# A change to a kernel

A Trainium2 kernel in Tile. Each change is traced through the code before it is run; then its result is given, and at the end why.

## The kernel

This version passes the check below.

~~~python
import math
from contextlib import ExitStack
import concourse.bass as bass
import concourse.tile as tile
from concourse import mybir
from concourse._compat import with_exitstack
from concourse.masks import make_identity
F32 = mybir.dt.float32
F32R = mybir.dt.float32r
AF = mybir.ActivationFunctionType
ALU = mybir.AluOpType
AX = mybir.AxisListType
P = 128
HD = 16
HP = 32
KS = 4 * HD
HG = 4
EPS_LN = 1e-5
EPS = 1e-6
Q_B = 128.0
ROPE_BASE = 10000.0
TWO_PI_HI = 6.28125
TWO_PI_LO = 2.0 * math.pi - 6.28125
ROUND = 1.5 * 2.0**23
SIN_MAX = 3.1415925
@with_exitstack
def xattn_ffn(
    ctx: ExitStack,
    tc: tile.TileContext,
    x: bass.AP,
    ctxT: bass.AP,
    pos: bass.AP,
    wq: bass.AP,
    wkv: bass.AP,
    wout: bass.AP,
    bout: bass.AP,
    wfcT: bass.AP,
    wprojT: bass.AP,
    out: bass.AP,
):
    nc = tc.nc
    B, S, D = x.shape
    C = ctxT.shape[1]
    F = wfcT.shape[1]
    NT = S // P
    NTT = B * NT
    KD, KC, KF = D // P, C // P, F // P
    NH = D // HD
    NG = NH // HG
    NS = 4
    NU = NT * HG // 2
    LEAD = 12
    FIRST = 10
    NES = 4
    VS = HD + 1
    FB = F // 512
    XH = 3
    RATE, RATE_END = 1.3, 1.1
    UB = 5
    PSUM = bass.MemoryType.PSUM
    const = ctx.enter_context(tc.tile_pool(name="const", bufs=1))
    big = ctx.enter_context(tc.tile_pool(name="big", bufs=1))
    small = ctx.enter_context(tc.tile_pool(name="small", bufs=4))
    dram = ctx.enter_context(tc.tile_pool(name="dram", bufs=1, space=bass.MemoryType.DRAM))
    x_sb = big.tile([P, NTT, D], F32, name="x_sb")
    wq_sb = big.tile([P, KD, D], F32, name="wq_sb", tag="w0")
    wkv_sb = big.tile([P, KC, 2 * D], F32, name="wkv_sb", tag="w1")
    wout_sb = big.tile([P, KD, D], F32, name="wout_sb")
    bout_sb = const.tile([P, D], F32, name="bout_sb")
    wfc_d = dram.tile([D, F], F32, name="wfc_d")
    wproj_d = dram.tile([F, D], F32, name="wproj_d")
    q_st, k_st = {}, {}
    q_d = [dram.tile([4 * D, S], F32, name=f"q_d{b}") for b in range(B)]
    k_d = [dram.tile([4 * D, S], F32, name=f"k_d{b}") for b in range(B)]
    av_d = [dram.tile([NG * P, S], F32, name=f"av_d{b}") for b in range(B)]
    rden_d = [dram.tile([NH, S], F32, name=f"rden_d{b}") for b in range(B)]
    trig_d = dram.tile([2, 2, HD // 2, B * S], F32, name="trig_d")
    attn = ExitStack()
    apool = attn.enter_context(tc.tile_pool(name="apool", bufs=2))
    ps_s = attn.enter_context(tc.tile_pool(name="ps_s", bufs=3, space=PSUM))
    ps_v = attn.enter_context(tc.tile_pool(name="ps_v", bufs=1, space=PSUM))
    ps_t = attn.enter_context(tc.tile_pool(name="ps_t", bufs=1, space=PSUM))
    ordered = {
        mybir.EngineType.PE,
        mybir.EngineType.DVE,
        mybir.EngineType.Activation,
        mybir.EngineType.SP,
        mybir.EngineType.Pool,
    }
    order = tc.manual_schedule(engines=ordered)
    order.__enter__()
    def load_x(b, t0=0, n=NT):
        nc.sync.dma_start(
            x_sb[:, b * NT + t0 : b * NT + t0 + n, :],
            x[b, t0 * P : (t0 + n) * P, :].rearrange("(t p) d -> p t d", p=P),
        )
    ctx_tiles = {}
    def load_ctx(b):
        ctx_tiles[b] = apool.tile([P, KC, S], F32, name=f"c_sb{b}", tag="c_sb", bufs=1)
        nc.sync.dma_start(ctx_tiles[b], ctxT[b].rearrange("(k p) s -> p k s", p=P))
    def load_columns(dst, w, c0, c1):
        nc.sync.dma_start(dst[:, :, c0:c1], w[:, c0:c1].rearrange("(k p) n -> p k n", p=P))
    TW = B * S // HD * 2
    trig_sb = apool.tile([P, 4, TW], F32, name="trig_sb", tag="es", bufs=NES)
    pos_sb = trig_sb[:, 0, :]
    load_x(0, 0, 1)
    for n in range(2):
        nc.scalar.dma_start(
            pos_sb[n * P // 2 : (n + 1) * P // 2, :],
            pos.rearrange("a (c w) -> a c w", w=TW)
            .unsqueeze(0)
            .to_broadcast([4, 2, B * S // TW, TW]),
        )
    for t in range(1, NT):
        load_x(0, t, 1)
    ctx_tiles[0] = apool.tile([P, KC, S], F32, name="c_sb0", tag="c_sb", bufs=1)
    nc.scalar.dma_start(ctx_tiles[0], ctxT[0].rearrange("(k p) s -> p k s", p=P))
    load_columns(wkv_sb, wkv, 0, P)
    load_columns(wq_sb, wq, 0, P)
    ident = const.tile([P, P], F32, name="ident")
    make_identity(nc, ident)
    ones = const.tile([P, P], F32, name="ones")
    nc.gpsimd.memset(ones, 1.0)
    mhalf = const.tile([P, NT], F32, name="mhalf")
    nc.gpsimd.memset(mhalf, -0.5)
    row = apool.tile([P, P], F32, name="row", tag="avs", bufs=1)
    r4 = row.rearrange("p (n i c) -> p n i c", n=2, i=4)
    for i in range(4):
        nc.gpsimd.memset(r4[:, :, i, :], ROPE_BASE ** (-i / 4.0))
    col = const.tile([P, 2], F32, name="col")
    nc.gpsimd.memset(col[0 : P // 2, 1:2], math.pi / 2)
    nc.gpsimd.memset(col[P // 2 : P, 1:2], 0.0)
    nc.vector.tensor_tensor(row, row, ident, ALU.mult)
    nc.vector.tensor_reduce(col[:, 0:1], row, AX.X, ALU.add)
    mparts = []
    for i in range(2):
        mp = apool.tile([P, NT, P], F32, name=f"mparts{i}", tag=f"mparts{i}", bufs=1)
        nc.gpsimd.memset(mp, 0.0)
        mparts.append(mp)
    sel_col = const.tile([P, 2], F32, name="sel_col")
    sel = const.tile([P, 2, P], F32R, name="sel")
    def make_sel():
        nc.vector.tensor_reduce(
            sel_col,
            ident.rearrange("p (h c) -> p h c", h=2)[:, :, 0:4].rearrange(
                "p h (l r) -> p r h l", r=2
            ),
            AX.XY,
            ALU.add,
        )
        for r in range(2):
            nc.vector.tensor_scalar(sel[:, r, :], ones, sel_col[:, r : r + 1], None, ALU.mult)
    VW = NH * VS + HD
    va = []
    for i in range(2):
        va_i = big.tile([P, NT, VW], F32, name=f"va{i}", tag=f"va{i}")
        nc.gpsimd.memset(va_i, 1.0)
        va.append(va_i)
    def rstd(var, scale, eps, n, name):
        r = small.tile([P, n], F32, name=name, tag=f"rstd{n}")
        nc.gpsimd.tensor_scalar(r, var, scale, eps, ALU.mult, ALU.add)
        nc.gpsimd.tensor_tensor(r, r, mhalf[:, :n], ALU.pow)
        return r
    trig = big.tile([P, 2, 2, S], F32, name="trig", tag="w5")
    def trig_tables():
        ang, turns, sines = (trig_sb[:, n, :] for n in range(1, 4))
        e = nc.vector
        e.tensor_scalar(ang, pos_sb, col[:, 0:1], col[:, 1:2], ALU.mult, ALU.add)
        e.tensor_scalar(turns, ang, 0.5 / math.pi, ROUND, ALU.mult, ALU.add)
        e.tensor_scalar(turns, turns, ROUND, None, ALU.subtract)
        for part in (TWO_PI_HI, TWO_PI_LO):
            e.scalar_tensor_tensor(ang, turns, -part, ang, ALU.mult, ALU.add)
        e.tensor_scalar(ang, ang, SIN_MAX, -SIN_MAX, ALU.min, ALU.max)
        half = P // 2
        nc.scalar.activation(sines, ang, AF.Sin)
        nc.scalar.activation(turns[half:, :], ang[half:, :], AF.Sin, scale=-1.0)
        for n, j, src in ((0, 0, sines), (0, 1, sines), (1, 0, turns), (1, 1, sines)):
            nc.sync.dma_start(
                trig_d[n, j].rearrange("r (c w) -> (r c) w", w=TW),
                src[n * half : (n + 1) * half, :],
            )
    def load_trig(b):
        for n in range(2):
            nc.sync.dma_start(
                trig[:, b % 2, n, :],
                trig_d[n]
                .rearrange("j r t -> (j r) t")[:, b * S : (b + 1) * S]
                .unsqueeze(0)
                .to_broadcast([P // HD, HD, S]),
            )
    later = {}, {}
    def put_off(k, f, end=0):
        later[end].setdefault(k, []).append(f)
    def run(k, end=0):
        for f in later[end].pop(k, []):
            f()
    def bank(name):
        if prologue[0]:
            return ps_s.tile([P, 2, S], F32, name=name, tag="s")[:, 0, :]
        return ps_t.tile([P, S], F32, name=name, tag="t")
    prologue = [True]
    norms = {}
    def norm1(b, t):
        if t == 0:
            norms[b] = [small.tile([P, NT, 2], F32, name=f"mv1_{b}", tag="mv1")]
        mv = norms[b][0]
        st = small.tile([P, 6], F32, name=f"st1_{b}_{t}", tag="st1")
        nc.vector.bn_stats(st, x_sb[:, b * NT + t, :])
        nc.vector.bn_aggr(mv[:, t, :], st)
        if t == NT - 1:
            norms[b].append(rstd(mv[:, :, 1], 1.0, EPS_LN, NT, f"r1_{b}"))
    xh, xT = {}, {}
    def normed(b, t):
        tt = b * NT + t
        mv, r = norms[b]
        xh[b, t] = apool.tile([P, D], F32, name=f"xh{tt}", tag="xh", bufs=XH)
        nc.vector.tensor_scalar(
            xh[b, t], x_sb[:, tt, :], mv[:, t, 0:1], r[:, t : t + 1], ALU.subtract, ALU.mult
        )
    def add_bias(b, t):
        nc.gpsimd.tensor_tensor(
            x_sb[:, b * NT + t, :], x_sb[:, b * NT + t, :], bout_sb, ALU.add
        )
    def product(p, w, x, start, stop):
        for j in range(P // HP):
            nc.tensor.matmul(
                p[j * HP : (j + 1) * HP, :],
                w[:, j * HP : (j + 1) * HP],
                x,
                start=start,
                stop=stop,
            )
    class Chore:
        def __init__(self, name, steps, step, post, cost=1.0, ready=0):
            self.name, self.steps, self.step, self.post = name, steps, step, post
            self.cost, self.ready, self.done = cost, ready, 0
        def go(self):
            if self.done == 0:
                self.p = bank(self.name)
            self.step(self.p, self.done)
            self.done += 1
            return self.done == self.steps
    def tokens(b, t, ready=0):
        def step(tp, _):
            if t == 0:
                xT[b] = big.tile([P, KD, S], F32, name=f"xT{b}", tag="w4")
            for k in range(KD):
                nc.tensor.transpose(
                    tp[:, k * P : (k + 1) * P], xh[b, t][:, k * P : (k + 1) * P], ident
                )
        def post(tp, k):
            put_off(
                k + 1,
                lambda: nc.scalar.copy(
                    xT[b][:, :, t * P : (t + 1) * P], tp.rearrange("p (k n) -> p k n", k=KD)
                ),
            )
            if b > 0 and t + XH < NT:
                put_off(k + 1, lambda: normed(b, t + XH), 1)
        return Chore(f"xtp{b}_{t}", 1, step, post, 0.7, ready)
    stored = set()
    SWAP = [(p // HD) * HD + (p + HD // 2) % HD for p in range(32)]
    def heads(b, n, what):
        name = f"{what}{b}_{n}"
        steps = KD if what == "q" else KC
        def step(p, k):
            src, w = (xT[b], wq_sb) if what == "q" else (ctx_tiles[b], wkv_sb)
            product(p, w[:, k, n * P : (n + 1) * P], src[:, k, :], k == 0, k == steps - 1)
        def post(p, k):
            e = nc.vector if prologue[0] else nc.gpsimd
            rot = apool.tile([P, S], F32, name=f"rot_{name}", tag="rot")
            oth = apool.tile([P, S], F32, name=f"oth_{name}", tag="oth")
            high = apool.tile([P, S], F32R, name=f"sh_{name}", tag="sh")
            low = apool.tile([P, S], F32, name=f"sl_{name}", tag="sl")
            dst = (q_d if what == "q" else k_d)[b][n * 4 * P : (n + 1) * 4 * P, :]
            rows = dst.rearrange("(p k) s -> k p s", k=4)
            def swap():
                nc.vector.stream_shuffle(oth, rot, SWAP)
                e.tensor_tensor(oth, oth, trig[:, b % 2, 1, :], ALU.mult)
                e.tensor_tensor(rot, rot, trig[:, b % 2, 0, :], ALU.mult)
                e.tensor_tensor(rot, rot, oth, ALU.add)
                if not prologue[0]:
                    e.tensor_copy(high, rot)
                    e.tensor_tensor(low, rot, high.bitcast(F32), ALU.subtract)
            def split():
                nc.scalar.copy(high, rot)
                e.tensor_tensor(low, rot, high.bitcast(F32), ALU.subtract)
            def store(part, blocks):
                for i in blocks:
                    nc.sync.dma_start(rows[i], part)
                if part is not high_f:
                    stored.add((b, n, what))
            high_f = high.bitcast(F32)
            hs, ls = ((0, 2), (1, 3)) if what == "q" else ((0, 1), (2, 3))
            put_off(k + 1, lambda: nc.scalar.copy(rot, p))
            put_off(k + 1, swap, 1)
            if prologue[0]:
                put_off(k + 1, split, 1)
            d = 1 if prologue[0] else 4
            put_off(k + d, lambda: store(high_f, hs), 1)
            put_off(k + d + (not prologue[0]), lambda: store(low, ls), 1)
        return Chore(f"{what}p{name}", steps, step, post)
    def values(b, t):
        def step(p, k):
            product(
                p,
                ctx_tiles[b][:, k, t * P : (t + 1) * P],
                wkv_sb[:, k, D : 2 * D],
                k == 0,
                k == KC - 1,
            )
        def post(p, k):
            put_off(
                k + 1,
                lambda: nc.scalar.copy(
                    va[b % 2][:, t, 0 : NH * VS].rearrange("p (h d) -> p h d", d=VS)[:, :, 0:HD],
                    p.rearrange("p (h d) -> p h d", d=HD),
                ),
            )
        return Chore(f"vp{b}_{t}", KC, step, post)
    def load_stacks(i):
        b, g = divmod(i, NG)
        r0 = g * HG * KS
        for n, st, d in (("k", k_st, k_d), ("q", q_st, q_d)):
            st[i] = big.tile([P, 2, S], F32R, name=f"{n}_st{i}", tag=f"{n}_st{i % NS}")
            nc.sync.dma_start(
                st[i].bitcast(F32),
                d[b][r0 : r0 + HG * KS, :].rearrange("(r p) s -> p r s", p=P),
            )
    half_rows = [slice(h * KS, (h + 1) * KS) for h in range(2)]
    mx = {}
    mrows = {}
    def logits(i, u):
        t, r = divmod(u, 2)
        lp = ps_s.tile([P, 2, S], F32, name=f"lp{i}_{u}", tag="s")
        for h, rows in enumerate(half_rows):
            nc.tensor.matmul(
                lp[:, h, :],
                q_st[i][rows, r, t * P : (t + 1) * P],
                k_st[i][rows, r, :],
                start=True,
                stop=True,
            )
        return lp
    def maxima(i, u, lp):
        t, r = divmod(u, 2)
        if u == 0:
            mx[i] = small.tile([P, NT, 2, 2], F32, name=f"mx{i}", tag="mx")
        nc.vector.tensor_reduce(mx[i][:, t, :, r], lp, AX.X, ALU.max, negate=True)
        if u == NU - 1:
            mp = mparts[i % 2].rearrange("p t (h c) -> p t h c", h=2)
            high = mp[:, :, :, 0:2]
            nc.vector.tensor_copy(high.bitcast(F32R), mx[i])
            nc.vector.tensor_tensor(
                mp[:, :, :, 2:4].bitcast(F32R), mx[i], high, ALU.subtract
            )
    def place_maxima(i):
        def step(tp, _):
            for t in range(NT):
                nc.tensor.transpose(tp[:, t * P : (t + 1) * P], mparts[i % 2][:, t, :], ident)
        def post(tp, k):
            mrows[i] = apool.tile([P, S], F32R, name=f"mrows{i}", tag="mrows")
            put_off(k + 1, lambda: nc.scalar.copy(mrows[i], tp))
        return Chore(f"mtp{i}", 1, step, post, 0.7)
    def exponentials(i, u):
        c, r = divmod(u, 2)
        sp = ps_s.tile([P, 2, S], F32, name=f"sp{i}_{u}", tag="s")
        for h, rows in enumerate(half_rows):
            nc.tensor.matmul(
                sp[:, h, :],
                k_st[i][rows, r, c * P : (c + 1) * P],
                q_st[i][rows, r, :],
                start=True,
                stop=False,
            )
        for h, rows in enumerate(half_rows):
            nc.tensor.matmul(
                sp[:, h, :], sel[rows, r, :], mrows[i][rows, :], start=False, stop=True
            )
        es = apool.tile([P, 2, S], F32, name=f"es{i}_{u}", tag="es", bufs=NES)
        nc.scalar.activation(es, sp, AF.Exp, scale=1.0 / math.sqrt(HD))
        return es
    def weigh(i, c, es, av):
        b, g = divmod(i, NG)
        for r in range(2):
            for h in range(2):
                j = 2 * r + h
                v0 = (g * HG + j) * VS
                nc.tensor.matmul(
                    av[j * HP : (j + 1) * HP, :],
                    va[b % 2][:, c, v0 : v0 + HP],
                    es[r][:, h, :],
                    start=c == 0,
                    stop=c == NT - 1,
                )
    aT = {}
    def attended(i, av, k):
        b, g = divmod(i, NG)
        n = g // 2
        avs = apool.tile([P, S], F32, name=f"avs{i}", tag="avs", bufs=1)
        nc.scalar.copy(avs, av)
        nc.sync.dma_start(av_d[b][g * P : (g + 1) * P, :], avs)
        if g == 0:
            aT[b] = big.tile([P, KD, S], F32, name=f"aT{b}", tag="aT", bufs=2)
        if g % 2 == 0:
            return
        rows = av_d[b][n * 2 * P : (n + 1) * 2 * P, :].rearrange("(h r) s -> h r s", r=HP)
        W = 2 * HG * S // P
        den = small.tile([P, W], F32, name=f"den{i}", tag="den", bufs=2)
        rec = rden_d[b][n * 2 * HG : (n + 1) * 2 * HG, :]
        def fetch():
            nc.sync.dma_start(den, rows[:, HD, :].rearrange("h (q w) -> h q w", w=W))
            nc.sync.dma_start(aT[b][:, n, :], rows[:, 0:HD, :])
        def invert():
            nc.vector.reciprocal(den, den)
            nc.sync.dma_start(rec.rearrange("h (q w) -> (h q) w", w=W), den)
        def spread():
            rb = big.tile([P, S], F32, name=f"rb{i}", tag="rb")
            nc.sync.dma_start(rb, rec.unsqueeze(1).to_broadcast([2 * HG, HD, S]))
            nc.gpsimd.tensor_tensor(aT[b][:, n, :], aT[b][:, n, :], rb, ALU.mult)
        put_off(k + 2, fetch, 1)
        put_off(k + 6, invert, 1)
        put_off(k + 7, spread, 1)
    def projected(b, t, ready=0):
        def step(p, k):
            product(
                p,
                aT[b][:, k, t * P : (t + 1) * P],
                wout_sb[:, k, :],
                k == 0,
                k == KD - 1,
            )
        tt = b * NT + t
        def post(p, k):
            put_off(
                k + 1, lambda: nc.vector.tensor_tensor(x_sb[:, tt, :], p, x_sb[:, tt, :], ALU.add)
            )
        return Chore(f"op{b}_{t}", KD, step, post, 1.0, ready)
    NW = F // P
    wsums = const.tile([P, 2 * NW], F32, name="wsums")
    gam_fc = const.tile([P, 3], F32, name="gam_fc")
    gam_pr = const.tile([P, 3], F32, name="gam_pr")
    def chunk(c):
        if c < NW:
            k, n = divmod(c, FB)
            rows, cols = slice(k * P, (k + 1) * P), slice(n * 512, (n + 1) * 512)
            return wfcT[rows, cols], wfc_d[rows, cols], gam_fc
        rows = slice((c - NW) * P, (c - NW + 1) * P)
        return wprojT[rows, :], wproj_d[rows, :], gam_pr
    def sum_chunk(c, k):
        w = apool.tile([P, D], F32, name=f"wm{c}", tag="wch", bufs=4)
        nc.sync.dma_start(w, chunk(c)[0])
        put_off(
            k + 4,
            lambda: nc.vector.tensor_reduce(
                wsums[:, c : c + 1], w, AX.X, ALU.add, apply_absolute_value=True
            ),
            1,
        )
    def sign_chunk(c, k):
        w = apool.tile([P, D], F32, name=f"ws{c}", tag="wch", bufs=4)
        src, dst, gam = chunk(c)
        nc.sync.dma_start(w, src)
        low = apool.tile([P, D], F32, name=f"low{c}", tag="low", bufs=1)
        def signs():
            nc.vector.scalar_tensor_tensor(w, w, gam[:, 1:2], low, ALU.is_gt, ALU.subtract)
        put_off(k + 2, lambda: nc.gpsimd.tensor_scalar(low, w, gam[:, 2:3], None, ALU.is_lt), 1)
        put_off(k + 5, signs, 1)
        put_off(k + 6, lambda: nc.sync.dma_start(dst, w), 1)
    def mean_abs(layer, gam):
        total = small.tile([P, 1], F32, name=f"total{layer}", tag="total")
        nc.vector.tensor_reduce(
            total, wsums[:, layer * NW : (layer + 1) * NW], AX.X, ALU.add
        )
        def step(gp, _):
            nc.tensor.matmul(gp[:, 0:1], ones, total, start=True, stop=True)
        def post(gp, k):
            def f():
                nc.vector.tensor_scalar(gam[:, 0:1], gp[:, 0:1], 1.0 / (F * D), None, ALU.mult)
                nc.vector.tensor_scalar(gam[:, 1:2], gam[:, 0:1], EPS, 0.5, ALU.add, ALU.mult)
                nc.vector.tensor_scalar(gam[:, 2:3], gam[:, 1:2], -1.0, None, ALU.mult)
            put_off(k + 1, f)
        return Chore(f"gp{layer}", 1, step, post, 0.3)
    wproj_sb = {}
    def load_second(i):
        for n in "kq":
            f = len(wproj_sb)
            w = big.tile([P, 2, D], F32R, name=f"wproj{f}", tag=f"{n}_st{i % NS}")
            nc.sync.dma_start(
                w.bitcast(F32),
                wproj_d[f * P : (f + 2) * P, :].rearrange("(k p) n -> p k n", p=P),
            )
            for k in range(2):
                wproj_sb[f + k] = w[:, k, :]
    mv1, f1, dT = {}, {}, {}
    def stats(i):
        st = small.tile([P, 6], F32, name=f"st2_{i}", tag="st2")
        mv1[i] = small.tile([P, 2], F32, name=f"mv2_{i}", tag="mv2")
        nc.vector.bn_stats(st, x_sb[:, i, :])
        nc.vector.bn_aggr(mv1[i], st)
        f1[i] = rstd(mv1[i][:, 1:2], 1.0 + EPS, EPS * EPS_LN, 1, f"r_a{i}")
    def prepare(i, pool, tag, bufs=2):
        d = pool.tile([P, D], F32, name=f"d{i}", tag=tag, bufs=bufs)
        nc.vector.tensor_scalar(
            d, x_sb[:, i, :], mv1[i][:, 0:1], f1[i], ALU.subtract, ALU.mult
        )
        return d
    def first_T(i, d, tp):
        b, t = divmod(i, NT)
        if t == 0:
            dT[b] = (
                big.tile([P, KD, S], F32R, name=f"dTh{b}", tag="aT", bufs=2),
                big.tile([P, KD, S], F32R, name=f"dTl{b}", tag=f"va{b % 2}"),
            )
        for k in range(KD):
            nc.tensor.transpose(tp[:, k, :], d[:, k * P : (k + 1) * P], ident)
        def split():
            high, low = (x[:, :, t * P : (t + 1) * P] for x in dT[b])
            nc.scalar.copy(high, tp)
            nc.vector.tensor_tensor(low, tp, high.bitcast(F32), ALU.subtract)
        return split
    def first_chore(t, ready):
        split = []
        def step(p, _):
            split.append(first_T(t, first_d.pop(t), p.rearrange("p (k n) -> p k n", k=KD)))
        return Chore(f"tp_d{t}", 1, step, lambda p, k: put_off(k + 1, split[0]), 0.7, ready)
    n_groups = B * NG
    n_units = n_groups * NU
    k0 = -1000
    def chore(c):
        nonlocal k0
        while not c.go():
            pass
        c.post(c.p, k0)
        k0 += 1
        run(k0)
        run(k0, 1)
    trig_tables()
    for t in range(NT):
        norm1(0, t)
    load_trig(0)
    load_columns(wkv_sb, wkv, D, 2 * D)
    load_columns(wkv_sb, wkv, P, D)
    load_columns(wq_sb, wq, P, D)
    for t in range(XH):
        normed(0, t)
    prologue[0] = False
    first_keys = heads(0, 0, "k")
    while not first_keys.go():
        pass
    prologue[0] = True
    for t in range(NT):
        chore(tokens(0, t))
        if t + XH < NT:
            normed(0, t + XH)
    first_keys.post(first_keys.p, k0)
    chore(heads(0, 0, "q"))
    load_stacks(0)
    load_stacks(1)
    for what in "kq":
        chore(heads(0, 1, what))
    make_sel()
    load_x(1)
    nc.sync.dma_start(bout_sb, bout.to_broadcast([P, D]))
    prologue[0] = False
    lps = {}
    fill = [values(0, t) for t in range(NT)]
    for n in range(FIRST + 1):
        k0 += 1
        run(k0)
        if n < FIRST:
            lps[n] = logits(*divmod(n, NU))
        if n > 0:
            maxima(*divmod(n - 1, NU), lps.pop(n - 1))
        run(k0, 1)
        if fill:
            if fill[0].go():
                fill[0].post(fill[0].p, k0)
                fill.pop(0)
        if n == NU + 1:
            c = place_maxima(0)
            c.go()
            c.post(c.p, k0)
    assert not fill
    nc.sync.dma_start(wout_sb, wout.rearrange("(k p) n -> p k n", p=P))
    k0 += 1
    for d in later:
        for k in sorted(d):
            d.setdefault(max(k - k0, 0), []).extend(d.pop(k))
    stream = []
    done = FIRST
    for s in range(n_units):
        stream.append(("s", s))
        lead = LEAD + 1 if s < n_units - 3 * NU else LEAD + 3
        for _ in range(2):
            if done < min(s + lead, n_units):
                stream.append(("l", done))
                done += 1
    bursts = [stream[j : j + 3] for j in range(0, len(stream), 3)]
    burst_of = {x: k for k, burst in enumerate(bursts) for x in burst}
    def when(i, u=0):
        return burst_of["s", i * NU + u]
    def prepared(b, ready):
        yield [tokens(b, t, ready) for t in range(NT)] + [
            heads(b, n, w) for n in range(2) for w in "kq"
        ] + [values(b, t) for t in range(NT)]
        yield [heads(b, 2, w) for w in "kq"]
        yield [heads(b, 3, w) for w in "kq"]
    def projections(b):
        return [projected(b, t, when((b + 1) * NG + 2, 4)) for t in range(NT)]
    queue = [heads(0, n, w) for n in (2, 3) for w in "kq"]
    queue += sum(prepared(1, when(2)), [])
    a, c2, c3 = prepared(2, when(NG))
    op = projections(0)
    queue += a + op[:2] + c2 + op[2:] + c3
    a, c2, c3 = prepared(3, when(2 * NG))
    queue += a + projections(1) + c2 + c3
    n_prep = len(queue)
    queue += projections(2)
    queue += [first_chore(t, when(n_groups - 2, 2 * t + 1) + 1) for t in range(NT)]
    n_queue = len(queue)
    loads_behind = {
        f"kpk{b}_3": lambda b=b: (load_ctx(b + 1), load_trig(b + 1)) for b in range(B - 1)
    }
    wanted = []
    urgent = []
    due = []
    av, es, first_d = {}, {}, {}
    open_chore = None
    credit = 0.0
    for k, burst in enumerate(bursts):
        run(k)
        for kind, s in burst:
            i, u = divmod(s, NU)
            if kind == "l":
                lp = logits(i, u)
                maxima(i, u, lp)
                if u == NU - 1:
                    urgent.append((k + 1, place_maxima(i)))
                continue
            b, g = divmod(i, NG)
            if i == 0 and u in (2, 5):
                wanted.append(2 + u // 4)
            if u == 6 and 4 <= i + 3 < n_groups:
                wanted.append(i + 3)
            while wanted and {(wanted[0] // NG, wanted[0] % NG // 2, w) for w in "kq"} <= stored:
                load_stacks(wanted.pop(0))
            if i in (0, 4) and u == 0:
                load_x(2 + i // 4)
            if u % 2 == 0 and (b == 0 and g == 0 or b < 2 and g == 5):
                norm1(b + 1 + (g > 0), u // 2)
            if u % 2 == 0 and u // 2 < XH and (b == 0 and g == 1 or b < 2 and g == 7):
                normed(b + 1 + (g > 1), u // 2)
            if g == 5 and u % 2 == 0:
                add_bias(b, u // 2)
            if u in (2, 6):
                c = 2 * i + u // 4
                if c < 2 * NW:
                    sum_chunk(c, k)
                c -= 18
                if 0 <= c < 2 * NW:
                    sign_chunk(c, k)
            if u == 6 and i in (8, 16):
                urgent.append((k, mean_abs(i // 8 - 1, (gam_fc, gam_pr)[i // 8 - 1])))
            if b == B - 1:
                if g >= NG - NS and u == NU - 1:
                    load_second(i)
                if g == 4 and u == 0:
                    wfc_sb = []
                    for n, tag in enumerate(("w0", "w1", "w4", "w5")):
                        wfc_sb.append(big.tile([P, F], F32R, name=f"wfc{n}", tag=tag))
                        nc.sync.dma_start(wfc_sb[n].bitcast(F32), wfc_d[n * P : (n + 1) * P, :])
                if g == 5 and u < NT:
                    stats(u)
                if g == 6 and u % 2 == 0:
                    first_d[u // 2] = prepare(u // 2, apool, "xh", XH)
            es[u] = exponentials(i, u)
            if u % 2:
                due.append((k + 1, i, u // 2, (es[u - 1], es[u])))
        run(k, 1)
        while due and due[0][0] <= k:
            _, j, c, e = due.pop(0)
            if c == 0:
                av[j] = ps_v.tile([P, S], F32, name=f"av{j}", tag="v")
            weigh(j, c, e, av[j])
            if c == NT - 1:
                put_off(k + 1, lambda j=j, k=k: attended(j, av.pop(j), k + 1))
        credit = min(credit + (RATE if n_queue - len(queue) < n_prep else RATE_END), 3.0)
        used_bank = False
        next_urgent = urgent[0][0] if urgent else 10**6
        g_next = min(
            (burst_of["l", j * NU + NU - 1] + 1
             for j in range(n_groups)
             if ("l", j * NU + NU - 1) in burst_of and burst_of["l", j * NU + NU - 1] + 1 >= k),
            default=10**6,
        )
        next_urgent = min(next_urgent, g_next)
        while True:
            if open_chore is None:
                if urgent and urgent[0][0] <= k:
                    if used_bank:
                        break
                    open_chore = urgent.pop(0)[1]
                    open_chore.urgent = True
                elif queue and queue[0].ready <= k and not used_bank and credit >= queue[0].cost:
                    c = queue[0]
                    if next_urgent <= k or c.steps > 2.2 * (next_urgent - k):
                        break
                    open_chore = queue.pop(0)
                    open_chore.urgent = False
                else:
                    break
            left = open_chore.steps - open_chore.done
            must = open_chore.urgent or next_urgent - k <= 1
            if not must and credit < open_chore.cost:
                break
            credit -= open_chore.cost
            if open_chore.go():
                if open_chore.name in loads_behind:
                    put_off(k + 1, loads_behind[open_chore.name], 1)
                open_chore.post(open_chore.p, k)
                open_chore = None
                used_bank = True
    assert not queue and not urgent and open_chore is None, (len(queue), len(urgent))
    for _, j, c, e in due:
        weigh(j, c, e, av[j])
    left = sorted(later[0].keys() | later[1].keys())
    attended(n_groups - 1, av.pop(n_groups - 1), left[-1])
    for k in left:
        run(k)
        run(k, 1)
    nc.scalar.activation(small.tile([P, 1], F32, name="gelu_1", tag="gelu_1"), ones[:, 0:1], AF.Gelu)
    left = sorted(later[1])
    run(left[0], 1)
    order.__exit__(None, None, None)
    attn.close()
    fpool = ctx.enter_context(tc.tile_pool(name="fpool", bufs=2))
    ps_h = ctx.enter_context(tc.tile_pool(name="ps_h", bufs=2, space=PSUM))
    ps_o = ctx.enter_context(tc.tile_pool(name="ps_o", bufs=1, space=PSUM))
    ps_x = ctx.enter_context(tc.tile_pool(name="ps_x", bufs=1, space=PSUM))
    ps_m = ctx.enter_context(tc.tile_pool(name="ps_m", bufs=1, space=PSUM))
    ones_r = fpool.tile([P, P], F32R, name="ones_r", bufs=1)
    wsum = fpool.tile([P, D], F32, name="wsum", bufs=1)
    hid, parts, acc, fin, outs, opre = {}, {}, {}, {}, {}, {}
    def xbank(name):
        return ps_x.tile([P, KD, P], F32, name=name, tag="x")
    def first(b, f):
        hp = ps_h.tile([P, S], F32, name=f"hp{b}_{f}", tag="h")
        for k in range(KD):
            for half in range(2):
                nc.tensor.matmul(
                    hp,
                    wfc_sb[k][:, f * P : (f + 1) * P],
                    dT[b][half][:, k, :],
                    start=half == 0 and k == 0,
                    stop=half == 1 and k == KD - 1,
                )
        hid[b, f] = fpool.tile([P, S], F32, name=f"h{b}_{f}", tag="h", bufs=3)
        nc.scalar.activation(hid[b, f], hp, AF.Gelu, scale=gam_fc[:, 0:1])
    def split(b, f):
        x = hid.pop((b, f))
        high = fpool.tile([P, S], F32R, name=f"hh{b}_{f}", tag="hh", bufs=UB)
        nc.scalar.copy(high, x)
        low = fpool.tile([P, S], F32R, name=f"hl{b}_{f}", tag="hl", bufs=UB)
        if f == 0:
            acc[b] = [
                fpool.tile([P, S], F32, name=f"acc{n}{b}", tag=f"acc{n}") for n in range(2)
            ]
            nc.scalar.activation(acc[b][1], x, AF.Square)
            nc.vector.tensor_tensor(low, x, high.bitcast(F32), ALU.subtract)
            acc[b].append(x)
        else:
            sq = fpool.tile([P, S], F32, name=f"sq{b}_{f}", tag="sq")
            nc.scalar.activation(sq, x, AF.Square)
            old = acc[b].pop() if f == 1 else acc[b][0]
            nc.vector.tensor_tensor(acc[b][0], old, x, ALU.add)
            nc.vector.tensor_tensor(low, x, high.bitcast(F32), ALU.subtract)
            nc.vector.tensor_tensor(acc[b][1], acc[b][1], sq, ALU.add)
        parts[b, f] = (high, low)
    def second(b, f, t):
        if f == 0 and t == 0:
            outs[b] = [
                ps_o.tile([P, D], F32, name=f"fp{b}_{i}", tag=f"o{i}") for i in range(NT)
            ]
        for half in range(2):
            nc.tensor.matmul(
                outs[b][t],
                parts[b, f][half][:, t * P : (t + 1) * P],
                wproj_sb[f],
                start=half == 0 and f == 0,
                stop=half == 1 and f == KF - 1,
            )
    def column_sums():
        p = ps_m.tile([P, D], F32, name="wsp", tag="m")
        for f in range(KF):
            nc.tensor.matmul(p, ones_r, wproj_sb[f], start=f == 0, stop=f == KF - 1)
        nc.scalar.copy(wsum, p)
    def totals(b):
        p = ps_m.tile([P, 2, NT], F32, name=f"tot{b}", tag="m")
        for n in range(2):
            for t in range(NT):
                nc.tensor.matmul(
                    p[:, n, t : t + 1],
                    acc[b][n][:, t * P : (t + 1) * P],
                    ones[:, 0:1],
                    start=True,
                    stop=True,
                )
        m = small.tile([P, 3, NT], F32, name=f"m{b}", tag="m")
        nc.vector.tensor_scalar(m[:, 0, :], p[:, 0, :], -1.0 / F, None, ALU.mult)
        nc.vector.tensor_scalar(m[:, 1, :], p[:, 1, :], 1.0 / F, None, ALU.mult)
        nc.gpsimd.tensor_tensor(m[:, 2, :], m[:, 0, :], m[:, 0, :], ALU.mult)
        nc.gpsimd.tensor_tensor(m[:, 1, :], m[:, 1, :], m[:, 2, :], ALU.subtract)
        nc.gpsimd.tensor_scalar(m[:, 1, :], m[:, 1, :], 0.0, None, ALU.max)
        r = rstd(m[:, 1, :], 1.0, EPS, NT, f"r_b{b}")
        nc.gpsimd.tensor_tensor(r, r, gam4, ALU.mult)
        fin[b] = (m, r)
    def centered(b, t):
        o = fpool.tile([P, D], F32, name=f"o{b}_{t}", tag="o", bufs=4)
        nc.vector.scalar_tensor_tensor(
            o, wsum, fin[b][0][:, 0, t : t + 1], outs[b][t], ALU.mult, ALU.add
        )
        opre[b, t] = o
    def finish(b, t):
        o = opre.pop((b, t))
        nc.vector.scalar_tensor_tensor(
            o, o, fin[b][1][:, t : t + 1], x_sb[:, b * NT + t, :], ALU.mult, ALU.add
        )
        nc.sync.dma_start(out[b, t * P : (t + 1) * P, :], o)
    ordered = {mybir.EngineType.PE, mybir.EngineType.DVE, mybir.EngineType.Activation}
    with tc.manual_schedule(engines=ordered):
        gam4 = small.tile([P, NT], F32, name="gam4", tag="gam4")
        nc.gpsimd.tensor_scalar(gam4, ones[:, 0:NT], gam_pr[:, 0:1], None, ALU.mult)
        steps = [(b, f) for b in range(B) for f in range(KF)]
        todo = list(steps)
        after = {}
        ds = {}
        hold = 0
        def behind(n, f):
            after.setdefault(n, []).append(f)
        for n, s in enumerate(left[1:]):
            behind(2 + n, lambda s=s: run(s, 1))
        for n in range(len(steps) + 4):
            on = n < len(steps)
            if on:
                b, f = steps[n]
                first(b, f)
                split(b, f)
                if f == KF - 1 and b + 1 < B:
                    behind(n + 1, lambda b=b: totals(b))
            if on and b == 0 and 6 <= f < 6 + NT:
                t = f - 6
                p = xbank(f"op{B - 1}_{t}").rearrange("p k n -> p (k n)")
                for k in range(KD):
                    nc.tensor.matmul(
                        p,
                        aT[B - 1][:, k, t * P : (t + 1) * P],
                        wout_sb[:, k, :],
                        start=k == 0,
                        stop=k == KD - 1,
                    )
                i = (B - 1) * NT + t
                nc.vector.tensor_tensor(x_sb[:, i, :], p, x_sb[:, i, :], ALU.add)
            if on and b + 1 < B:
                at = (10, 11, 13, 14) if b == 0 else (6, 9, 12, 14)
                for t in range(NT):
                    i = (b + 1) * NT + t
                    if f == at[t] - 4:
                        stats(i)
                    elif f == at[t] - 2:
                        ds[i] = prepare(i, fpool, "d")
                    elif f == at[t]:
                        first_T(i, ds.pop(i), xbank(f"tp_d{i}"))()
            if n == 3:
                nc.vector.tensor_copy(ones_r, ones)
            if n == 7:
                column_sums()
            count = 0
            while todo and count < 2 and n >= hold:
                sb, sf = todo[0]
                m = sb * KF + sf
                if on and n - m < 2:
                    break
                if sb == B - 1 and sf >= KF - 2:
                    break
                todo.pop(0)
                count += 1
                for t in range(NT):
                    second(sb, sf, t)
                if sf == KF - 1:
                    hold = n + 3
                    for t in range(NT):
                        behind(n, lambda b=sb, t=t: centered(b, t))
                        behind(n + 1 + t, lambda b=sb, t=t: finish(b, t))
                    break
            for x in after.pop(n, []):
                x()
            if not on and len(todo) == 2:
                break
        for n in sorted(after):
            for x in after[n]:
                x()
        for t in range(NT):
            for sb, sf in todo:
                second(sb, sf, t)
            if t == 0:
                totals(B - 1)
            centered(B - 1, t)
            if t > 0:
                finish(B - 1, t - 1)
        finish(B - 1, NT - 1)
def kernel(
    x,
    ctx_1024,
    fside_BxSx2_0,
    L0_xattn_Wq,
    L0_xattn_Wkv,
    L0_xattn_Wout,
    L0_xattn_bout,
    L0_ffn_w_fc,
    L0_ffn_w_proj,
):
    import numpy as np
    import concourse.bacc as bacc
    from concourse.bass_utils import run_bass_kernel_spmd
    D = np.shape(x)[-1]
    def by_pair(w):
        w = np.asarray(w)
        w = w.reshape(w.shape[0], D // HD, 2, 4, 2).transpose(0, 1, 4, 3, 2)
        return w.reshape(w.shape[0], D)
    wkv = np.asarray(L0_xattn_Wkv)
    arrays = {
        "x": np.asarray(x),
        "ctxT": np.asarray(ctx_1024).transpose(0, 2, 1),
        "pos": np.asarray(fside_BxSx2_0).reshape(-1, 2).T,
        "wq": by_pair(L0_xattn_Wq),
        "wkv": np.concatenate([by_pair(wkv[:, :D]), wkv[:, D:]], axis=1),
        "wout": np.asarray(L0_xattn_Wout),
        "bout": np.asarray(L0_xattn_bout).reshape(1, D),
        "wfcT": np.asarray(L0_ffn_w_fc).T,
        "wprojT": np.asarray(L0_ffn_w_proj).T,
    }
    arrays = {f"in_{k}": np.ascontiguousarray(a) for k, a in arrays.items()}
    nc = bacc.Bacc("TRN2", target_bir_lowering=False, num_devices=1)
    args = [
        nc.dram_tensor(k, a.shape, mybir.dt.from_np(a.dtype), kind="ExternalInput").ap()
        for k, a in arrays.items()
    ]
    args.append(nc.dram_tensor("out", np.shape(x), F32, kind="ExternalOutput").ap())
    with tile.TileContext(nc) as tc:
        xattn_ffn(tc, *args)
    r = run_bass_kernel_spmd(nc, [arrays], core_ids=[0])
    return r.results[0]["out"]
~~~

## The check

Each version is built for the chip and then run in the instruction-level simulator with its race detector on. The run must end, and the outputs must be finite and agree with the reference within bounds. A version can fail by a data race, a semaphore race, a deadlock, NaN or inf, wrong values, a read of memory that it has not written, or a refusal by the build. The simulator fills memory that was never written with NaN and refuses most reads of bytes that still belong to an earlier tile. Tile gives a tile its slot at its first write; tiles of one tag take their slots in the order in which the code first writes them, while other ready work may be reordered; a deadlock over slots is found when the kernel is built. The race detector takes semaphore waits and drains, with what follows from them, as order. Queue order serves between TensorE's matmuls and transposes, except in the row-tile case below; on another engine it does not order a compute instruction's write after an earlier compute instruction's read, whatever the distance. It also counts as data races, when nothing orders them, two engines on one PSUM bank and 32-partition quadrant, reads included; two matmuls from different row tiles of one tiling mode into one bank and quadrant; and two Pool instructions in which different Q7 cores both read or both write the same 16 partitions, the cores being counted from each operand's start partition. A wait on an engine's compute instruction covers its earlier compute instructions. Most reads of SBUF or PSUM bytes last written under another tensor's name are refused, padding included.

## Change 1, to the kernel above

~~~diff
--- before.py
+++ after.py
@@ -49,7 +49,7 @@
     NG = NH // HG
     NS = 4
     NU = NT * HG // 2
-    LEAD = 12
+    LEAD = 14
     FIRST = 10
     NES = 4
     VS = HD + 1
@@ -240,24 +240,23 @@
             self.step(self.p, self.done)
             self.done += 1
             return self.done == self.steps
-    def tokens(b, t, ready=0):
-        def step(tp, _):
-            if t == 0:
-                xT[b] = big.tile([P, KD, S], F32, name=f"xT{b}", tag="w4")
-            for k in range(KD):
+    half_rows = [slice(h * KS, (h + 1) * KS) for h in range(2)]
+    def transposed(name, tiles):
+        tp = ps_s.tile([P, 2, S], F32, name=name, tag="s")
+        for n, x in enumerate(tiles):
+            for h, rows in enumerate(half_rows):
                 nc.tensor.transpose(
-                    tp[:, k * P : (k + 1) * P], xh[b, t][:, k * P : (k + 1) * P], ident
+                    tp[:, h, n * KS : (n + 1) * KS], x[rows, :], ident[rows, rows]
                 )
-        def post(tp, k):
-            put_off(
-                k + 1,
-                lambda: nc.scalar.copy(
-                    xT[b][:, :, t * P : (t + 1) * P], tp.rearrange("p (k n) -> p k n", k=KD)
-                ),
-            )
-            if b > 0 and t + XH < NT:
-                put_off(k + 1, lambda: normed(b, t + XH), 1)
-        return Chore(f"xtp{b}_{t}", 1, step, post, 0.7, ready)
+        return tp[:, :, 0 : len(tiles) * KS].rearrange("p h (n j) -> p h n j", j=KS)
+    def by_half(x):
+        return x.rearrange("p n (h j) -> p h n j", h=2)
+    def tokens(b, t):
+        if t == 0:
+            xT[b] = big.tile([P, KD, S], F32, name=f"xT{b}", tag="w4")
+        x = xh[b, t]
+        tp = transposed(f"xtp{b}_{t}", [x[:, k * P : (k + 1) * P] for k in range(KD)])
+        nc.scalar.copy(by_half(xT[b][:, :, t * P : (t + 1) * P]), tp)
     stored = set()
     SWAP = [(p // HD) * HD + (p + HD // 2) % HD for p in range(32)]
     def heads(b, n, what):
@@ -327,7 +326,6 @@
                 st[i].bitcast(F32),
                 d[b][r0 : r0 + HG * KS, :].rearrange("(r p) s -> p r s", p=P),
             )
-    half_rows = [slice(h * KS, (h + 1) * KS) for h in range(2)]
     mx = {}
     mrows = {}
     def logits(i, u):
@@ -355,13 +353,9 @@
                 mp[:, :, :, 2:4].bitcast(F32R), mx[i], high, ALU.subtract
             )
     def place_maxima(i):
-        def step(tp, _):
-            for t in range(NT):
-                nc.tensor.transpose(tp[:, t * P : (t + 1) * P], mparts[i % 2][:, t, :], ident)
-        def post(tp, k):
-            mrows[i] = apool.tile([P, S], F32R, name=f"mrows{i}", tag="mrows")
-            put_off(k + 1, lambda: nc.scalar.copy(mrows[i], tp))
-        return Chore(f"mtp{i}", 1, step, post, 0.7)
+        mrows[i] = apool.tile([P, S], F32R, name=f"mrows{i}", tag="mrows")
+        tp = transposed(f"mtp{i}", [mparts[i % 2][:, t, :] for t in range(NT)])
+        nc.scalar.copy(by_half(mrows[i].rearrange("p (t n) -> p t n", t=NT)), tp)
     def exponentials(i, u):
         c, r = divmod(u, 2)
         sp = ps_s.tile([P, 2, S], F32, name=f"sp{i}_{u}", tag="s")
@@ -512,18 +506,16 @@
                 big.tile([P, KD, S], F32R, name=f"dTh{b}", tag="aT", bufs=2),
                 big.tile([P, KD, S], F32R, name=f"dTl{b}", tag=f"va{b % 2}"),
             )
-        for k in range(KD):
-            nc.tensor.transpose(tp[:, k, :], d[:, k * P : (k + 1) * P], ident)
-        def split():
-            high, low = (x[:, :, t * P : (t + 1) * P] for x in dT[b])
-            nc.scalar.copy(high, tp)
-            nc.vector.tensor_tensor(low, tp, high.bitcast(F32), ALU.subtract)
-        return split
-    def first_chore(t, ready):
-        split = []
-        def step(p, _):
-            split.append(first_T(t, first_d.pop(t), p.rearrange("p (k n) -> p k n", k=KD)))
-        return Chore(f"tp_d{t}", 1, step, lambda p, k: put_off(k + 1, split[0]), 0.7, ready)
+        high, low = (x[:, :, t * P : (t + 1) * P] for x in dT[b])
+        tiles = [d[:, k * P : (k + 1) * P] for k in range(KD)]
+        if tp is None:
+            tp = transposed(f"tp_d{i}", tiles)
+            high, low = by_half(high), by_half(low)
+        else:
+            for k in range(KD):
+                nc.tensor.transpose(tp[:, k, :], tiles[k], ident)
+        nc.scalar.copy(high, tp)
+        nc.vector.tensor_tensor(low, tp, high.bitcast(F32), ALU.subtract)
     n_groups = B * NG
     n_units = n_groups * NU
     k0 = -1000
@@ -550,7 +542,7 @@
         pass
     prologue[0] = True
     for t in range(NT):
-        chore(tokens(0, t))
+        tokens(0, t)
         if t + XH < NT:
             normed(0, t + XH)
     first_keys.post(first_keys.p, k0)
@@ -578,9 +570,7 @@
                 fill[0].post(fill[0].p, k0)
                 fill.pop(0)
         if n == NU + 1:
-            c = place_maxima(0)
-            c.go()
-            c.post(c.p, k0)
+            place_maxima(0)
     assert not fill
     nc.sync.dma_start(wout_sb, wout.rearrange("(k p) n -> p k n", p=P))
     k0 += 1
@@ -601,23 +591,22 @@
     def when(i, u=0):
         return burst_of["s", i * NU + u]
     def prepared(b, ready):
-        yield [tokens(b, t, ready) for t in range(NT)] + [
-            heads(b, n, w) for n in range(2) for w in "kq"
-        ] + [values(b, t) for t in range(NT)]
+        qs = [heads(b, n, w) for n in range(2) for w in "kq"] + [values(b, t) for t in range(NT)]
+        qs[0].ready = ready
+        yield qs
         yield [heads(b, 2, w) for w in "kq"]
         yield [heads(b, 3, w) for w in "kq"]
     def projections(b):
         return [projected(b, t, when((b + 1) * NG + 2, 4)) for t in range(NT)]
     queue = [heads(0, n, w) for n in (2, 3) for w in "kq"]
-    queue += sum(prepared(1, when(2)), [])
-    a, c2, c3 = prepared(2, when(NG))
+    queue += sum(prepared(1, when(2, 6)), [])
+    a, c2, c3 = prepared(2, when(NG + 1))
     op = projections(0)
     queue += a + op[:2] + c2 + op[2:] + c3
-    a, c2, c3 = prepared(3, when(2 * NG))
+    a, c2, c3 = prepared(3, when(2 * NG + 1))
     queue += a + projections(1) + c2 + c3
     n_prep = len(queue)
     queue += projections(2)
-    queue += [first_chore(t, when(n_groups - 2, 2 * t + 1) + 1) for t in range(NT)]
     n_queue = len(queue)
     loads_behind = {
         f"kpk{b}_3": lambda b=b: (load_ctx(b + 1), load_trig(b + 1)) for b in range(B - 1)
@@ -625,23 +614,29 @@
     wanted = []
     urgent = []
     due = []
-    av, es, first_d = {}, {}, {}
+    av, es = {}, {}
     open_chore = None
     credit = 0.0
+    heads_of = {}
     for k, burst in enumerate(bursts):
         run(k)
+        todo = heads_of.pop(k, [])
+        if todo:
+            todo.pop(0)()
+            if todo:
+                heads_of[k + 1] = todo + heads_of.get(k + 1, [])
         for kind, s in burst:
             i, u = divmod(s, NU)
             if kind == "l":
                 lp = logits(i, u)
                 maxima(i, u, lp)
                 if u == NU - 1:
-                    urgent.append((k + 1, place_maxima(i)))
+                    heads_of.setdefault(k + 2, []).insert(0, lambda i=i: place_maxima(i))
                 continue
             b, g = divmod(i, NG)
             if i == 0 and u in (2, 5):
                 wanted.append(2 + u // 4)
-            if u == 6 and 4 <= i + 3 < n_groups:
+            if u == 3 and 4 <= i + 3 < n_groups:
                 wanted.append(i + 3)
             while wanted and {(wanted[0] // NG, wanted[0] % NG // 2, w) for w in "kq"} <= stored:
                 load_stacks(wanted.pop(0))
@@ -649,8 +644,10 @@
                 load_x(2 + i // 4)
             if u % 2 == 0 and (b == 0 and g == 0 or b < 2 and g == 5):
                 norm1(b + 1 + (g > 0), u // 2)
-            if u % 2 == 0 and u // 2 < XH and (b == 0 and g == 1 or b < 2 and g == 7):
-                normed(b + 1 + (g > 1), u // 2)
+            if u % 2 == 0 and (b == 0 and g == 1 or b < 2 and g == 7):
+                n, t = b + 1 + (g > 1), u // 2
+                normed(n, t)
+                heads_of.setdefault(k + 2, []).append(lambda n=n, t=t: tokens(n, t))
             if g == 5 and u % 2 == 0:
                 add_bias(b, u // 2)
             if u in (2, 6):
@@ -673,7 +670,8 @@
                 if g == 5 and u < NT:
                     stats(u)
                 if g == 6 and u % 2 == 0:
-                    first_d[u // 2] = prepare(u // 2, apool, "xh", XH)
+                    d = prepare(u // 2, apool, "xh", XH)
+                    heads_of.setdefault(k + 2, []).append(lambda t=u // 2, d=d: first_T(t, d, None))
             es[u] = exponentials(i, u)
             if u % 2:
                 due.append((k + 1, i, u // 2, (es[u - 1], es[u])))
@@ -688,13 +686,6 @@
         credit = min(credit + (RATE if n_queue - len(queue) < n_prep else RATE_END), 3.0)
         used_bank = False
         next_urgent = urgent[0][0] if urgent else 10**6
-        g_next = min(
-            (burst_of["l", j * NU + NU - 1] + 1
-             for j in range(n_groups)
-             if ("l", j * NU + NU - 1) in burst_of and burst_of["l", j * NU + NU - 1] + 1 >= k),
-            default=10**6,
-        )
-        next_urgent = min(next_urgent, g_next)
         while True:
             if open_chore is None:
                 if urgent and urgent[0][0] <= k:
@@ -870,7 +861,7 @@
                     elif f == at[t] - 2:
                         ds[i] = prepare(i, fpool, "d")
                     elif f == at[t]:
-                        first_T(i, ds.pop(i), xbank(f"tp_d{i}"))()
+                        first_T(i, ds.pop(i), xbank(f"tp_d{i}"))
             if n == 3:
                 nc.vector.tensor_copy(ones_r, ones)
             if n == 7:
~~~

### Trace

1. The diff, hunk by hunk.
- `LEAD` goes from 12 to 14, which shifts the logits stream, the `ps_s` tag `s` rotation and the `k_st`/`q_st` slots.
- `transposed` and `by_half` are new. Transposes move from `bank()` to a two-bank `ps_s` tile, in 64-row halves.
- `tokens` is now immediate: `xT[b]` (tag `w4`, one slot) is written by `nc.scalar.copy` at the call.
- `place_maxima` is immediate and writes `mrows`.
- `first_T` gets a `tp is None` branch into `dTh`/`dTl`, and `first_chore` is gone.
- Prologue and fill call the immediate forms.
- `prepared` drops the token chores from `queue`, and the ready times move.
- `heads_of` starts one deferred head per burst. `place_maxima` comes two bursts after its last logits, `tokens` two bursts after `normed`.
- `load_stacks` is wanted at `u == 3`. The fourth `normed` comes from the stream.
- The `g_next` guard is gone.

2. Sizes. `transpose` of [P, D] needs KD*P <= 512, and `wfcT` chunks of 512 columns fill [P, D], so D = 512, KD = 4, S = 512, NT = 4, NU = 8, NG = 8. `load_second` covers 16 row blocks, so F = 2048. C is not printed. The fill loop has 11 turns and must finish 4*KC value steps (`assert not fill`), so KC is 1 or 2. The space for `wkv_sb` beside tag `w1` of 8 KiB ([P, KC, 1024] fp32 with KC = 2 is exactly 8 KiB) and `RATE` 1.3 suit KC = 2: a batch has 24 head steps, 8 value steps and 16 projection steps, with about 43 bursts to run them in. This stays an inference.

3. Do the half-row transposes collide? h = 0 reads partitions 0-63 and writes `tp[:, 0, ...]`, one 2 KiB bank. h = 1 reads 64-127 and writes the next bank. The Trainium skill's PSUM page forbids different row tiles in one bank at once; here each row tile has its own bank. Slot reuse waits on the ACT or DVE reader. Closed.

4. Is the layout right? `tp[p, h, n*64+j]` equals `x_n[h*64+j, p]`. `by_half` addresses column h*64+j of block n, in [P, 2, 4, 64] on both sides. Three free dims already occur in `make_sel`'s `tensor_reduce`. The transposes only overwrite, so no written-bits matter. `ident[rows, rows]` is a 64x64 identity in the same partitions as `x[rows, :]`. Values agree.

5. Is `mrows[i]` there before `exponentials(i, 0)`? In steady state l(i,7) follows s = 8i-7, so 7 s-units or 14 elements, over 4 bursts, remain. The head is at +2 with a small backlog. `place_maxima(0)` is at n = 9, after `maxima(0, 7)` at n = 8. Closed.

6. Are the stacks loaded before their logits? s2 appends 2 to `wanted`, and its pair was stored in the prologue. l16 follows s3. Group 4 is wanted at s11 and read by l32 after s18. Closed for these trips.

7. Who frees `xT[0]` before `xT[1]` is written? Tag `w4` has one slot. Formerly the token chores of batch 1 stood in `queue` behind `heads(0, 3, "q")`, so all readers of `xT[0]` came first. That ordering is removed. The stream:
- s0 l10 l11 | s1 l12 l13 | s2 l14 l15 | s3 l16 l17 | s4 l18 s5 | l19 s6 l20 | s7 l21 s8 | l22 s9 l23 | s10 l24 s11.
- s8 is (i=1, u=0), position 20, burst 6. It calls `normed(1, 0)` and puts `tokens(1, 0)` in `heads_of[8]`.
- `place_maxima(2)`, from l23 in burst 7, lands in burst 9.

8. When do the readers of `xT[0]` end, with KC = 2? Credit gains 1.3 a burst, a step costs 1, and `urgent` is empty.
- b0: k2 step 1, 0.3 left. b1: k2 done, 0.6.
- b2: q2 step 1, 0.9. b3: steps 2 and 3, 0.2. b4: q2 done, 0.5.
- b5: k3 step 1, 0.8. b6: k3 done, 1.1, and `used_bank` stops a new chore.
- b7: q3 steps 1 and 2, 0.4. b8: q3 step 3, 0.7. b9: q3 step 4.
So `product(p, w[...], src[:, k, :], ...)` with `src = xT[0]` is still emitted in bursts 8 and 9, after the `xT[1]` copy at the head of burst 8.

9. Can the engines get past this? `tc.manual_schedule` orders PE, ACT, DVE, SP and Pool. The ACT copy into `xT[1]` waits for the slot, hence for q3 step 4 on PE. Behind it on ACT are the Exps of s10 and s11. PE holds `tp` in one `ps_s` slot, sp10 in another and sp11 in the third, after DVE frees lp24. At the head of burst 9, `place_maxima(2)` needs a fourth `ps_s` tile, which only ACT can free. q3 step 4 stands behind it on PE. ACT waits for PE and PE for ACT: a cycle.

10. With KC = 1, would it close? k2 b0, q2 b1-b3, k3 b4, q3 b5-b7, ending one burst before `tokens(1, 0)`. So the finding rests on KC = 2, which step 2 favours without proving it.

11. The others. `normed(1, 3)` at burst 10 takes the `xh` slot of t = 0, whose transposes were emitted in burst 8: fine. In batch 2, `tokens(2, 0)` is due at burst 40 (s56, position 116, burst 38). The 32 steps of batch 1 start at burst 16 (s22) and, at 1.3 a burst, end near 38-40, so the same hazard on `w4` recurs with hardly any margin. `first_T` into `aT` and `va` tags comes at group 30, after their batch-1 and batch-2 readers. No further fault.

12. Forecast. Values, banks and operand shapes hold. The fault met first is the one-slot `w4` tag: `xT[1]` is requested in burst 8 while PE still owes reads of `xT[0]` in burst 9. That should be found as a slot deadlock at build. The doubt is the unprinted C.

Verdict before the run: it deadlocks (chance of passing: 27 in 100).

### Result

The version deadlocked.

~~~text
DeadlockException: Deadlock detected!
Tile xT1_731 (needed by I-741, InstTensorCopy from kernel.py::259) is waiting for a slot of tag 'w4' of pool 'big' (bufs=1); all of that tag's slots are held by xT0_196.
Tile mtp2_777 (needed by I-778, InstMatmult from kernel.py::248) is waiting for a slot of tag 's' of pool 'ps_s' (bufs=3); all of that tag's slots are held by sp1_2_746, sp1_3_758, xtp1_0_732.
If the tiles on a line above must be live at the same time, raise bufs= for their tag or give some of them another tag.
  line 941, in kernel: with tile.TileContext(nc) as tc:
~~~

## Trying a fix

Steps 7 to 9 already found this fault. The message's xT1 is the copy that `tokens(1, 0)` emits in burst 8, while xT0 keeps the only `w4` slot until burst 9. mtp2 is step 9's fourth tile; sp1_2, sp1_3 and xtp1_0 hold the three `s` slots.

~~~diff
--- before.py
+++ after.py
@@ -648,5 +648,5 @@
                 n, t = b + 1 + (g > 1), u // 2
                 normed(n, t)
-                heads_of.setdefault(k + 2, []).append(lambda n=n, t=t: tokens(n, t))
+                heads_of.setdefault(k + 4, []).append(lambda n=n, t=t: tokens(n, t))
             if g == 5 and u % 2 == 0:
                 add_bias(b, u // 2)
~~~

With KC = 2, the last query steps fall in bursts 9, 39 and 84; first tokens move to 10, 42 and 85, which also cures batch 3, due at 83 before. Last tokens, at 14, 46 and 90, precede ready times 16, 49 and 92. The fourth `normed` shares bursts 10, 42 and 85 but follows the token head, so its `xh` slot frees. One-burst margins and a hidden second fault remain the risks. Chance of passing: 85 in 100.

The patched version passed the check.

The pass confirms that the patch cures the fault for the check; the patched version was not run on a chip. It keeps the immediate half-row transposes and adds no wait, it only makes `tokens` due two bursts later. The burst numbers of the forecast recount from the printed code with KC = 2, but no run printed them or tested batch 3's cure alone.

## Why change 1 failed

The deciding rule is in the code: `manual_schedule` keeps each engine in program order and `w4` has one slot, so a copy into the new tile that is emitted before the last read of the old one holds up ACT until PE has done that read. Here PE cannot reach that read without a `ps_s` slot that only ACT can free. Before the change the next batch's token chores stood in `queue` behind the chore `heads(b, 3, "q")`, which protected that order.

On a chip. The build stops while the instructions are being ordered, so no program exists and nothing reaches a chip.

The trace in hindsight. The verdict was right, and so was its cause. Steps 7 to 9 decided it: the burst table and the credit sums recount. Step 5 is slightly off: from l23 at position 23 to s16 at position 36 there are 13 positions, not 14; its closure stands.

Steps 2 and 8 rested on an unprinted C. The `assert not fill` line limits KC to 1 or 2, and KC = 1 ends the query chore in burst 7, so the deadlock settles KC = 2.

Step 11 puts the recurrence in batch 2. Carried on, the credit sums end that query chore in burst 39, one before its tokens are due at 40. The recurrence is in batch 3, with tokens due at 83 and the query chore ending at 84. In the patched version the tokens come later in all three batches.

To carry over. When work that first writes a tile in a reused slot is moved from a queue to fixed times, work out by burst when the last reader of the slot's old tile is issued, for every reuse of the slot. If that reader comes later, follow what each in-order engine has queued between the two.
